# A change to a kernel

A Trainium2 kernel in Tile. Each change is traced through the code before it is run; then its result is given, and at the end why.

## The inputs

From the reference program:

~~~python
kernel_name = 'mk_adaln_ffn_d1_seqx_r2_178a76'
~~~

The reference program's inputs, by name, type and shape:

~~~text
x: float32 [2, 2048, 512]
cond_1024: float32 [2, 512]
L0_cond_weight: float32 [512, 512]
L0_ffn_gate_w: float32 [2, 512]
L0_ffn_w1: float32 [2, 512, 2048]
L0_ffn_b1: float32 [2, 2048]
L0_ffn_w2: float32 [2, 2048, 512]
L0_ffn_b2: float32 [2, 512]
L0_ffn_sw1: float32 [512, 2048]
L0_ffn_sb1: float32 [2048]
L0_ffn_sw2: float32 [2048, 512]
L0_ffn_sb2: float32 [512]
~~~

## The kernel

This version passes the check below. Parts that the changes do not touch are left out, as marked.

~~~python
import math
from contextlib import ExitStack
import concourse.bass as bass
import concourse.tile as tile
from concourse import mybir
from concourse.bass import ts
from concourse._compat import with_exitstack
F32 = mybir.dt.float32
I32 = mybir.dt.int32
AF = mybir.ActivationFunctionType
ALU = mybir.AluOpType
@with_exitstack
def kernel_body(
    ctx: ExitStack,
    tc: tile.TileContext,
    xT: bass.AP,
    x: bass.AP,
    condT: bass.AP,
    cw: bass.AP,
    gate: bass.AP,
    w1: bass.AP,
    w2: bass.AP,
# ... lines 23 to 27 left out
):
    nc = tc.nc
    P = 128
    D, N = xT.shape
    B = condT.shape[2]
    E = gate.shape[0]
    H = sw1.shape[1]
    assert E == 2
    KD = D // P
    K2 = KD // 2
    T = 512
    NT = N // T
    TPB = NT // B
    NB = N // P
    HC = H // P
    H2 = HC // 2
    GC = 4
    NG = H // (GC * P)
    U = 2 * T
    NU = N // U
    NLARGE = NU - 1
    MID = NLARGE * U
    MID2 = MID + T
    SMALL = MID2 + 2 * P
    NSMALL = 3
    L = SMALL + NSMALL * P
    NS = L // P
    SCALE = 1.0 / math.sqrt(D)
    EPS = 1e-8
    TIE = 2.0 ** -25
# ... lines 58 to 60 left out
    const = ctx.enter_context(tc.tile_pool(name="const", bufs=1))
    wpool = ctx.enter_context(tc.tile_pool(name="wpool", bufs=3))
    work = ctx.enter_context(tc.tile_pool(name="work", bufs=1))
    dram = ctx.enter_context(tc.tile_pool(name="dram", bufs=1, space=bass.MemoryType.DRAM))
    psum = ctx.enter_context(tc.tile_pool(name="psum", bufs=4, space=bass.MemoryType.PSUM))
    def bank(tag, name):
        return psum.tile([P, T], F32, tag=tag, name=name)
    def io(name, shape=None):
        return work.tile(shape or [P, D], F32, tag="io", name=name, bufs=4)
    zs_all = work.tile([P, 7, K2, T], F32, tag="zs", name="zs_all")
    B11, T1, T2, T4, B21, B22, B12 = range(7)
    def zslot(i, W=T):
        return zs_all[:, i].rearrange("p k w -> p (k w)")[:, : K2 * W].rearrange("p (k w) -> p k w", k=K2)
    zD = dram.tile([N + P, D], F32, name="zD")
    zTD = [dram.tile([P, KD, U], F32, name=f"zTD{u}") for u in range(NU)]
    accD = dram.tile([N + P, D], F32, name="accD")
    s1S = dram.tile([1, H2, P, 4, K2, P], F32, name="s1S")
    s2S = dram.tile([1, 4, P, H2, D // 2], F32, name="s2S")
    s1E = dram.tile([E, H2, P, 4, K2, P], F32, name="s1E")
    s2E = dram.tile([E, 4, P, H2, D // 2], F32, name="s2E")
    H4 = H2 // 2
    LV, MV = ("A11", "A12", "A22", "S1", "S2", "S3", "S4"), ("a11", "S2", "S3", "S1", "a22", "a12", "S4")
    w2S = dram.tile([1, 7, P, 7, H4, P], F32, name="w2S")
    w2E = dram.tile([E, 7, P, 7, H4, P], F32, name="w2E")
    zeroR = dram.tile([E, D], F32, name="zeroR")
    zeroC = dram.tile([E, P, KD], F32, name="zeroC")
    cond_sb = const.tile([P, KD, B], F32, name="cond_sb")
    nc.sync.dma_start(cond_sb, condT)
    cw_sb = wpool.tile([P, KD, D], F32, tag="w2", name="cw_sb")
# ... lines 90 to 92 left out
    def load_xT(u):
        xt[u] = work.tile([P, KD, U], F32, tag=f"h{u % 2}", name=f"xt{u}")
        for t in range(2):
            nc.sync.dma_start(xt[u][:, :, ts(t, T)], xT_v[:, :, u * U + t * T : u * U + (t + 1) * T])
    xt[0] = work.tile([P, KD, U], F32, tag="h0", name="xt0")
# ... lines 98 to 102 left out
    b1_sb = const.tile([P, E + 1, HC], F32, name="b1_sb")
    nc.scalar.dma_start(b1_sb, b1T.rearrange("e p c -> p e c"))
    gate_sb = wpool.tile([P, E, D], F32, tag="w1", name="gate_sb")
    nc.scalar.dma_start(gate_sb, gate.unsqueeze(0).to_broadcast([P, E, D]))
    b2_sb = wpool.tile([P, D], F32, tag="w1", name="b2_sb")
    nc.scalar.dma_start(b2_sb[: E + 1, :], b2)
    ident = const.tile([P, P], F32, name="ident")
# ... lines 110 to 114 left out
    before = const.tile([P, P], F32, name="before")
# ... lines 116 to 120 left out
    ones = const.tile([P, P], F32, name="ones")
# ... lines 122 to 126 left out
    tok_i = const.tile([P, NB], I32, name="tok_i")
    nc.gpsimd.iota(tok_i, pattern=[[P, NB]], base=0, channel_multiplier=1)
    tok_f = const.tile([P, NB], F32, name="tok_f")
    nc.vector.tensor_copy(tok_f, tok_i)
    col_i = const.tile([P, P], I32, name="col_i")
    nc.gpsimd.iota(col_i, pattern=[[1, P]], base=0, channel_multiplier=0)
    col_f = const.tile([P, P], F32, name="col_f")
    nc.vector.tensor_copy(col_f, col_i)
    pad_f = const.tile([P, 1], F32, name="pad_f")
    nc.vector.tensor_scalar(pad_f, tok_f[:, :1], float(N + 1), None, add)
    def sums(o, a11, a12, a21, a22):
        s1, s2, s3, s4 = o
        nc.vector.tensor_add(s1, a21, a22)
        nc.vector.tensor_sub(s2, s1, a11)
        nc.vector.tensor_sub(s3, a11, a21)
        nc.vector.tensor_sub(s4, a12, s2)
    ys = const.tile([P, KD, B], F32, name="ys")
    nc.vector.tensor_scalar_mul(ys, cond_sb, SCALE)
    cws = work.tile([P, B, KD, D], F32, tag="O", name="cws")
    def modulate(b):
        for k in range(KD):
            nc.vector.tensor_scalar_mul(cws[:, b, k, :], cw_sb[:, k, :], ys[:, k, b : b + 1])
    def halves(w):
        return [w[:, j * K2 : (j + 1) * K2, i * K2 * P : (i + 1) * K2 * P] for i in range(2) for j in range(2)]
    def sums0(b, tile):
        sums([tile[:, i] for i in range(4)], *halves(cws[:, b]))
        return tile
    modulate(0)
    cwS = {0: sums0(0, wpool.tile([P, 4, K2, K2 * P], F32, tag="w2", name="cwS0"))}
    ys2 = const.tile([P, KD, B], F32, name="ys2")
    nc.vector.tensor_mul(ys2, ys, ys)
    cw2 = wpool.tile([P, KD, D], F32, tag="w2", name="cw2")
    for k in range(KD):
        nc.scalar.activation(cw2[:, k, :], cw_sb[:, k, :], AF.Square)
    dd = const.tile([P, KD, B], F32, name="dd")
    bsum = const.tile([P, KD], F32, name="bsum")
    def modulation_parts():
        var = const.tile([P, KD, B], F32, name="var")
# ... lines 165 to 167 left out
        vr = work.tile([P, D], F32, tag="zrow", name="vr", bufs=2)
# ... lines 169 to 174 left out
        root = const.tile([P, KD, B], F32, name="root")
        nc.scalar.activation(root, var, AF.Sqrt)
        d0 = const.tile([P, KD, B], F32, name="d0")
        nc.vector.reciprocal(d0, root)
        nt = const.tile([P, KD, B], F32, name="nt")
# ... lines 180 to 185 left out
        for o in range(KD):
            nc.tensor.matmul(
                pb[:, o : o + 1], b2_sb[: E + 1, ts(o, P)], ones[: E + 1, :1], start=True, stop=True
            )
        nc.vector.tensor_copy(bsum, pb[:, :KD])
        yield
    modulation = modulation_parts()
    gdiff = work.tile([P, D], F32, tag="zrow", name="gdiff", bufs=2)
    def job1(e, c):
        r = work.tile([P, KD, 2, P], F32, tag="cr", name="r1", bufs=2)
        for i in range(2):
            nc.gpsimd.dma_start(
                r[:, :, i, :], w1[e][:, ts(c + i * H2, P)].rearrange("(k p) h -> p k h", p=P)
            )
        def make():
            o = work.tile([P, 4, K2, P], F32, tag="cs", name="o1", bufs=2)
            lo, hi = slice(0, K2), slice(K2, KD)
            sums([o[:, i] for i in range(4)], r[:, lo, 0], r[:, hi, 0], r[:, lo, 1], r[:, hi, 1])
            nc.gpsimd.dma_start(s1E[e, c], o)
        return make
    def job2(src, dst, c, eng):
        r = work.tile([P, 2, D], F32, tag="cr", name="r2", bufs=2)
        eng.dma_start(r, src.rearrange("(i c p) d -> c p i d", p=P, i=2)[c])
        def make():
            o = work.tile([P, 4, D // 2], F32, tag="cs", name="o2", bufs=2)
            lo, hi = slice(0, D // 2), slice(D // 2, D)
            sums([o[:, i] for i in range(4)], r[:, 0, lo], r[:, 1, lo], r[:, 0, hi], r[:, 1, hi])
            nc.gpsimd.dma_start(dst.rearrange("s p c d -> c p s d")[c], o)
        return make
    def split_twice(src, q, dst, tiles, stored=None, store=None, then=None):
        r, S, Y = tiles()
        nc.gpsimd.dma_start(r, src.rearrange("(j k q p) d -> q p (j k) d", p=P, q=H4, k=2)[q])
        if stored is not None:
            for k in range(2):
                nc.gpsimd.dma_start(S[:, :, k], stored.rearrange("s p (k q) d -> q k p s d", q=H4)[q, k])
        yield
        half = slice(0, D // 2), slice(D // 2, D)
        if stored is None:
            sums(
                [S[:, i] for i in range(4)],
                r[:, 0:2, half[0]], r[:, 2:4, half[0]], r[:, 0:2, half[1]], r[:, 2:4, half[1]],
            )
            for k in range(2):
                nc.gpsimd.dma_start(store.rearrange("s p (k q) d -> q k p s d", q=H4)[q, k], S[:, :, k])
            yield
        def group(l0, n, x, y):
            out = dst[l0 : l0 + n].rearrange("l p m q d -> q m p l d")[q]
            s2_, s3_, s1_, s4_ = (y[:, :, i] for i in range(4))
            sums((s1_, s2_, s3_, s4_), x(0, 0), x(1, 0), x(0, 1), x(1, 1))
            for i, m in enumerate(("S2", "S3", "S1", "S4")):
                nc.gpsimd.dma_start(out[MV.index(m)], y[:, :, i])
            for m, k, c in (("a11", 0, 0), ("a22", 1, 1), ("a12", 1, 0)):
                nc.gpsimd.dma_start(out[MV.index(m)], x(k, c))
        group(3, 4, lambda k, m: S[:, :, k, ts(m, P)], Y)
        yield
        y = work.tile([P, 2, 4, P], F32, tag="cs", name="yr", bufs=2)
        rj = r.rearrange("p (j k) d -> p j k d", k=2)
        group(0, 2, lambda k, m: rj[:, :, k, ts(m, P)], y)
        y2 = work.tile([P, 1, 4, P], F32, tag="cs", name="yr2", bufs=2)
        group(2, 1, lambda k, m: rj[:, 1:2, k, D // 2 + m * P : D // 2 + (m + 1) * P], y2)
        yield
        if then:
            then(r)
            yield
    part = {}
    rb1 = const.tile([P, E, HC], F32, name="rb1")
    nc.vector.tensor_scalar_max(rb1, b1_sb[:, :E, :], 0.0)
    zero_late = []
    def zeros_add(e, q, r):
        if q == 0:
            part[e] = work.tile([P, D], F32, tag="zrow", name=f"part{e}", bufs=2)
        for i in range(4):
            s = rb1[:, e, i * H4 + q : i * H4 + q + 1]
            if q == 0 and i == 0:
                nc.vector.tensor_scalar_mul(part[e], r[:, i, :], s)
            else:
                nc.vector.scalar_tensor_tensor(part[e], r[:, i, :], s, part[e], ALU.mult, add)
        if q == H4 - 1:
            zero_late.append(lambda: zeros_end(e))
    def zeros_end(e):
        pc = bank("pa", f"pcr{e}")
        nc.tensor.matmul(pc[:1, :D], ones[:, :1], part[e], start=True, stop=True)
        row = io(f"crow{e}")
        nc.vector.tensor_copy(row[:1, :], pc[:1, :D])
        nc.gpsimd.dma_start(zeroR[1 - e].unsqueeze(0), row[:1, :])
        pc = bank("pa", f"pcc{e}")
        for o in range(KD):
            nc.tensor.matmul(pc[:, o : o + 1], part[e][:, ts(o, P)], ones[:, :1], start=True, stop=True)
        col = const.tile([P, KD], F32, name=f"ccol{e}")
        nc.vector.tensor_copy(col, pc[:, :KD])
        nc.gpsimd.dma_start(zeroC[1 - e], col)
    class Jobs:
        def __init__(self, jobs):
            self.jobs, self.make = jobs, None
        def step(self):
            make, self.make = self.make, (self.jobs.pop(0)() if self.jobs else None)
            if make:
                make()
    shared_jobs = Jobs([lambda c=c: job2(sw2, s2S[0], c, nc.sync) for c in range(H2)])
    expert_jobs = Jobs([lambda e=e, c=c: job1(e, c) for e in range(E) for c in range(H2)])
    def job_tiles(r):
        def tiles():
            a = [wpool.tile([P, 4 * D], F32, tag="w2", name=f"job{i}") for i in range(3)]
            return (
                a[0].rearrange("p (i d) -> p i d", i=4),
                a[1].rearrange("p (s k d) -> p s k d", s=4, k=2),
                a[2].rearrange("p (l m d) -> p l m d", l=4, m=4),
            )
        return tiles
    def z_tiles():
        flat = zs_all.rearrange("p s k w -> p (s k w)")
        n = 4 * D
        at = [flat[:, (1 + 2 * i) * n // 2 : (3 + 2 * i) * n // 2] for i in range(3)]
        return (
            at[0].rearrange("p (i d) -> p i d", i=4),
            at[1].rearrange("p (s k d) -> p s k d", s=4, k=2),
            at[2].rearrange("p (l m d) -> p l m d", l=4, m=4),
        )
    def shared_split():
        for q in range(H4):
            yield from split_twice(sw2, q, w2S[0], z_tiles, stored=s2S[0])
    def expert_split():
        for e in range(E):
            for q in range(H4):
                yield from split_twice(
                    w2[e], q, w2E[e], job_tiles(q), store=s2E[e], then=lambda r: zeros_add(e, q, r)
                )
    shared_split, expert_split = shared_split(), expert_split()
    def split_step(which):
        for f in zero_late[:]:
            zero_late.remove(f)
            f()
        next(which, None)
    score = const.tile([P, NB], F32, name="score")
    mask = const.tile([P, NB], F32, name="mask")
    zt = {}
    def rows_of(u, j, tag="pa"):
        pt = bank(tag, f"pt{u}_{j}")
        for k in range(KD):
            nc.tensor.transpose(pt[:, ts(k, P)], zt[u][:, k, ts(j, P)], ident)
        zr = io(f"zr{u}_{j}")
        nc.scalar.copy(zr, pt)
        junk = work.tile([P, D], F32, tag="zp", name=f"junk{u}_{j}")
        c = u * (U // P) + j
        nc.vector.scalar_tensor_tensor(
            junk, zr, 1.0, gdiff, ALU.mult, ALU.mult, accum_out=score[:, c : c + 1],
        )
        nc.gpsimd.dma_start(zD[ts(c, P), :], zr)
    def z_sums(W=T):
        z = [zslot(i, W) for i in range(7)]
        nc.vector.tensor_sub(z[T1], z[B12], z[B11])
        nc.vector.tensor_sub(z[T2], z[B22], z[T1])
        nc.vector.tensor_sub(z[B12], z[B22], z[B12])
        nc.vector.tensor_sub(z[T4], z[B21], z[T2])
    def load_z(u):
        for slot, k, t in ((B11, 0, 0), (B21, K2, 0), (B22, K2, T), (B12, 0, T)):
            nc.gpsimd.dma_start(zslot(slot), zTD[u][:, k : k + K2, t : t + T])
    lo, hi, t0, t1 = slice(0, K2), slice(K2, KD), slice(0, T), slice(T, U)
    def z_unit(u):
        b = u * U // (N // B)
        x_ = xt[u]
        z_ = zt[u] = work.tile([P, KD, U], F32, tag=f"h{2 + u % 2}", name=f"zt{u}")
        rows = list(range(U // P)) if u > 0 else []
        a11, a12, a21, a22 = halves(cws[:, b])
        s1, s2, s3, s4 = (cwS[b][:, i] for i in range(4))
        x11, x12, x21, x22 = x_[:, lo, t0], x_[:, lo, t1], x_[:, hi, t0], x_[:, hi, t1]
        x1, x2, x4 = (
            work.tile([P, K2, T], F32, tag=tag, name=f"x{i}_{u}", bufs=2)
# ... lines 354 to 368 left out
        def temps(tag):
            return [work.tile([P, T], F32, tag=tag, name=f"z{tag}{u}_{i}", bufs=2) for i in range(K2)]
        def scaled(o, i, k):
            nc.scalar.mul(o, i, dd[:, k, b : b + 1])
        c1, u2, u3 = temps("s1"), temps("u2"), temps("u3")
# ... lines 374 to 403 left out
        if u == 1:
            cwS[1] = sums0(1, wpool.tile([P, 4, K2, K2 * P], F32, tag="w2", name="cwS1"))
# ... lines 406 to 425 left out
    def small(name, shape=None, dtype=F32):
        return const.tile(shape or [P, 1], dtype, name=name)
    def sort_parts():
# ... lines 429 to 470 left out
        NPC = NLARGE + 2 + NSMALL
# ... lines 472 to 479 left out
        yield
        def step(acc, r, at, by, name):
            jump = small(name, [P, NB])
            nc.vector.tensor_scalar(jump, r, at, by, ALU.is_ge, ALU.mult)
            nc.vector.tensor_add(acc, acc, jump)
        def line(name, of, by, plus):
            v = small(name)
            nc.vector.tensor_scalar(v, of, by, plus, ALU.mult, add)
            return v
# ... lines 489 to 493 left out
        by = line("by0", ua, -1.0, float(MID + T))
        nc.vector.tensor_sub(by, by, tb)
        step(pos0, r0, ua, by, "j0")
        at = small("at1")
# ... lines 498 to 502 left out
        at = line("at2", ua, -1.0, float(MID))
# ... lines 504 to 517 left out
        lo = small("lo", [P, NB])
        nc.vector.tensor_copy(lo, lo_i)
        hi = small("hi", [P, NB])
# ... lines 521 to 526 left out
        G = 4
# ... lines 528 to 551 left out
        box["idx"] = idx
        yield
    sort = sort_parts()
    late = []
    def begin_late(n):
        for i in range(min(n, len(late))):
            if not isinstance(late[i], list):
                late[i] = [late[i]()]
    def run_late(n, ahead=2):
        begin_late(n)
        for _ in range(min(n, len(late))):
            late.pop(0)[0]()
        begin_late(ahead)
    def unit(name, W, src, bias, row, hooks, after):
        V = 2 * W
        def half_bank(tag, name):
            return bank(tag, name)[:, :W]
        weights, a2, d2, ws, split = src
        h11, h22, h21, h12 = (
            work.tile([P, H2, W], F32, tag=f"h{i}", name=f"h{i}{name}") for i in range(4)
        )
        last = None
        ws = list(ws) + [weights(c) for c in range(len(ws), 2)]
        for c in range(H2):
            if c == 0:
                ws[0][1]()
            if c + 1 < H2:
                ws[c + 1][1]()
            if len(ws) < min(c + 3, H2):
                ws.append(weights(c + 2))
            w = ws[c][0]
            def product(ps, wi, zi, start, stop, w=w):
                for k in range(K2):
                    nc.tensor.matmul(
                        ps, w[:, wi + k, :], zslot(zi, W)[:, k, :],
                        start=(start and k == 0), stop=(stop and k == K2 - 1),
                        skip_group_check=not start,
                    )
            def temp(tag):
                return work.tile([P, W], F32, tag=tag, name=f"{tag}{name}_{c}", bufs=2)
            def relu(o, i, half, c=c):
                hc = c + half * H2
                nc.scalar.activation(o, i, AF.Relu, bias=bias[:, hc : hc + 1], scale=1.0)
            s1, u2, u3 = temp("s1"), temp("u2"), temp("u3")
# ... lines 596 to 604 left out
            relu(h11[:, c, :], p1, 0)
            for f in hooks.get(("in", c), ()):
                f()
            p7 = half_bank("pa", f"p7{name}_{c}")
            product(p7, 10, B12, True, True)
            nc.vector.tensor_add(u3, p7, u2)
            p5 = half_bank("po", f"p5{name}_{c}")
            product(p5, 6, T1, True, True)
            nc.vector.tensor_add(h22[:, c, :], p5, u3)
            relu(h22[:, c, :], h22[:, c, :], 1)
            p4 = half_bank("pa", f"p4{name}_{c}")
            product(p4, 4, T4, True, True)
            nc.vector.tensor_add(h21[:, c, :], p4, u3)
            relu(h21[:, c, :], h21[:, c, :], 1)
            def last(c=c, p5=p5, u2=u2, product=product, relu=relu):
                product(p5, 12, B22, False, True)
                nc.vector.tensor_add(h12[:, c, :], p5, u2)
                relu(h12[:, c, :], h12[:, c, :], 0)
            if c > 0:
                run_late(2)
            for f in hooks.get(c, ()):
                f()
        last()
        run_late(len(late))
        o_t = work.tile([P, KD, V], F32, tag="O", name=f"o{name}")
        lo, hi, t0, t1 = slice(0, K2), slice(K2, KD), slice(0, W), slice(W, V)
        o11, o12, o21, o22 = o_t[:, lo, t0], o_t[:, lo, t1], o_t[:, hi, t0], o_t[:, hi, t1]
        def at(name):
            for f in hooks.get(name, ()):
                f()
        left, right = slice(0, D // 2), slice(D // 2, D)
        def layer2_once():
            def product(tag, j, wsrc, h, ps=None):
                w = wpool.tile([P, H2, D // 2], F32, tag="w2", name=f"w2{name}_{j}")
                nc.sync.dma_start(w, wsrc)
                start = ps is None
                if start:
                    ps = [half_bank(tag, f"q{j}{name}_{i}") for i in range(K2)]
# ... lines 643 to 648 left out
                return ps
            def block_sums(o, x0, x1):
                for c in range(0, H2, 2):
                    nc.vector.tensor_sub(o[:, c : c + 2, :], x0[:, c : c + 2, :], x1[:, c : c + 2, :])
            def tt(o, ps, v):
                for i in range(K2):
                    nc.vector.tensor_add(o[:, i], ps[i], v[:, i])
            def stt(o, ps, b, v):
                for i in range(K2):
                    nc.vector.scalar_tensor_tensor(o[:, i], ps[i], b[:, i : i + 1], v[:, i], add, add)
# ... lines 659 to 667 left out
            for i in range(K2):
                nc.scalar.activation(o11[:, i], q1[i], AF.Identity, bias=row[:, i : i + 1], scale=1.0)
            block_sums(h12, h22, h12)
            at("m1")
            block_sums(h22, h22, h11)
            q7 = product("pa", 7, d2(2), h12)
            block_sums(h21, h21, h22)
            q6 = product("po", 6, d2(1), h22)
            at("m2")
            tt(o21, q6, o22)
            nc.vector.tensor_add(o12, o12, o21)
            tt(o21, q7, o21)
            q5 = product("po", 5, d2(0), h11)
            at("m3")
            stt(o22, q5, row[:, K2:], o21)
            stt(o12, q5, row[:, :K2], o12)
            q4 = product("pa", 4, a2(1)[:, :, right], h21)
            at("m4")
            stt(o21, q4, row[:, K2:], o21)
        def layer2_twice():
            Q = W // 2
            c1, c2 = (work.tile([P, K2, W], F32, tag="cr", name=f"c{i}{name}", bufs=2) for i in range(2))
            def quarter(x):
                return x.rearrange("p k w -> p (k w)").rearrange("p (c q) -> p c q", q=Q)
            places = [quarter(zslot(i, W)) for i in range(7)] + [quarter(c1)]
            def difference(o, x0, x1):
                return [
                    lambda c=c: nc.vector.tensor_sub(o[:, c : c + 2, :], x0[:, c : c + 2, :], x1[:, c : c + 2, :])
                    for c in range(0, H2, 2)
                ]
            class Operand:
                def __init__(self, x, at):
                    left, right = slice(0, Q), slice(Q, W)
                    b11, b12, b21, b22 = x[:, :H4, left], x[:, :H4, right], x[:, H4:, left], x[:, H4:, right]
                    t1, t2, t4 = (places[i] for i in at[:3])
                    t3 = places[at[3]] if len(at) > 3 else b12
                    self.of = {"a11": b11, "S1": t1, "S2": t2, "S3": t3, "a22": t4, "a12": b21, "S4": b22}
                    self.sums = [
                        lambda: nc.vector.tensor_sub(t1, b12, b11),
                        lambda: nc.vector.tensor_sub(t2, b22, t1),
                        lambda: nc.vector.tensor_sub(t3, b22, b12),
                        lambda: nc.vector.tensor_sub(t4, b21, t2),
                    ]
            x1, x3, x2 = Operand(h11, (0, 1, 2, 3)), Operand(h22, (4, 5, 6, 7)), Operand(h21, (0, 1, 2, 3))
            x5, x7 = Operand(h11, (4, 5, 6, 7)), Operand(h12, (1, 2, 3))
            x6, x4 = Operand(h22, (4, 5, 6)), Operand(h21, (1, 2, 3))
            def plus(o, x, b=None):
                if b is None:
                    return [lambda: nc.vector.tensor_add(o, o, x)]
                return [
                    lambda i=i: nc.vector.scalar_tensor_tensor(
                        o[:, i], o[:, i], b[:, i : i + 1], x[:, i], add, add
                    )
                    for i in range(K2)
                ]
            def seven(step, l, x, o, fill):
                w = []
                for i, (m0, m1) in enumerate(((0, 4), (4, 7))):
                    t = wpool.tile([P, m1 - m0, H4, P], F32, tag="w2", name=f"w2{name}_{step}_{i}")
                    nc.sync.dma_start(t, split(LV.index(l))[:, m0 * H4 * P : m1 * H4 * P].rearrange(
                        "p (m c d) -> p m c d", c=H4, d=P))
                    w += [t[:, m] for m in range(m1 - m0)]
                o11, o12, o21, o22 = (o[:, i, j * Q : (j + 1) * Q] for i in range(2) for j in range(2))
                fill, n = list(fill), 0
                def product(m, tag=None, ps=None):
                    start = ps is None
                    if start:
                        ps = bank(tag, f"{m}{name}_{step}")[:, :Q]
                    for c in range(H4):
                        nc.tensor.matmul(
                            ps, w[MV.index(m)][:, c, :], x.of[m][:, c, :],
                            start=(start and c == 0), stop=(c == H4 - 1), skip_group_check=not start,
                        )
                    return ps
                def more():
                    nonlocal n
                    n += 1
                    upto = -(-len(fill) * n // 7)
                    for f in fill[len(done) : upto]:
                        f()
                        done.append(f)
                    at(("n", step, n))
                def temp(tag):
                    return work.tile([P, Q], F32, tag=tag, name=f"{tag}{name}_{step}", bufs=2)
                done = []
                s1, u2, u3 = temp("s1"), temp("u2"), temp("s1")
                p1 = product("a11", "po")
                nc.scalar.copy(s1, p1)
                more()
                p5 = product("S1", "po")
                more()
                p6 = product("S2", "pa")
                nc.vector.tensor_add(u2, p6, s1)
                more()
                p7 = product("S3", "pa")
                nc.vector.tensor_add(u3, p7, u2)
                nc.vector.tensor_add(o22, p5, u3)
                more()
                p4 = product("a22", "pa")
                nc.vector.tensor_add(o21, p4, u3)
                more()
                product("a12", ps=p1)
                nc.scalar.copy(o11, p1)
                more()
                product("S4", ps=p5)
                nc.vector.tensor_add(o12, p5, u2)
                more()
            at("m0")
            for f in x1.sums:
                f()
            rlo, rhi = row[:, :K2], row[:, K2:]
            seven(1, "A11", x1, o21, x3.sums)
            seven(3, "S4", x3, o12, difference(h11, h12, h11) + x2.sums)
            seven(2, "A12", x2, o11, difference(h12, h22, h12) + x5.sums)
            seven(5, "S1", x5, o22, difference(h22, h22, h11) + x7.sums)
            at("m2")
            seven(7, "S3", x7, c1, difference(h21, h21, h22) + x6.sums)
            seven(6, "S2", x6, c2, x4.sums + plus(o12, o22) + plus(o22, c1) + plus(o11, o21, rlo))
            at("m3")
            seven(4, "A22", x4, c2, plus(o21, c2) + plus(o12, o21, rlo)
                  + plus(o22, o21, rhi) + plus(o21, c1))
            at("m4")
            for f in plus(o21, c2, rhi):
                f()
        if split is None:
            layer2_once()
        else:
            layer2_twice()
        def put(j):
            then = after(j)
            def rest():
                pt = bank("pa", f"po{name}_{j}")
                for k in range(KD):
                    nc.tensor.transpose(pt[:, ts(k, P)], o_t[:, k, ts(j, P)], ident)
                then(pt)
            return rest
# ... lines 804 to 806 left out
    def piece(name, zt, n, load, bias, hooks, after):
        po = [bank("po", f"po{name}_{j}") for j in range(n // P)]
        prev = None
        def layer2(wt, h, g, thens=None):
            for j in range(n // P):
                for c in range(GC):
                    nc.tensor.matmul(
                        po[j], h[:, c, ts(j, P)], wt[:, c, :],
                        start=(g == 0 and c == 0), stop=(g == NG - 1 and c == GC - 1),
                    )
                if thens:
                    thens[j](po[j])
        for g in range(NG):
            wa, wb = load(g)
            h = work.tile([P, GC, T], F32, tag=f"h{g % 2}", name=f"h{name}_{g}")
# ... lines 822 to 839 left out
    def hosted(name, zt, load, bias, after):
        W = 2 * P
        po = []
        ws = [load(0, W)]
        def step(c):
            w = ws[c]
            if c + 1 < H2:
                ws.append(load(c + 1, W))
            if c == 0:
                po.append(bank("po", f"po{name}"))
            h = work.tile([P, 2, P], F32, tag="hs", name=f"h{name}_{c}", bufs=2)
            ph = bank("pa", f"ph{name}_{c}")
            for i in range(2):
                for k in range(KD):
                    nc.tensor.matmul(
                        ph[:, ts(i, P)], w[:, k * W + i * P : k * W + (i + 1) * P], zt[:, k, :],
                        start=(k == 0), stop=(k == KD - 1),
                    )
            for i in range(2):
                hc = 2 * c + i
                nc.scalar.activation(
                    h[:, i, :], ph[:, ts(i, P)], AF.Relu, bias=bias[:, hc : hc + 1], scale=1.0
                )
            def second():
                for i in range(2):
                    at = KD * W + i * D
                    nc.tensor.matmul(
                        po[0], h[:, i, :], w[:, at : at + D],
                        start=(c == 0 and i == 0), stop=(c == H2 - 1 and i == 1),
                    )
                if c == H2 - 1:
                    after(0)(po[0])
            box[name] = second
        hooks = {("in", c): [lambda c=c: step(c)] for c in range(H2)}
        hooks.update({c: [lambda: box.pop(name)()] for c in range(H2)})
        return hooks
    def shared_after(u):
        def after(j):
            c = u * (U // P) + j
            xr = io(f"xr{c}")
            nc.gpsimd.dma_start(xr, x[ts(c, P), :])
            def then(pt):
                nc.vector.tensor_add(xr, pt, xr)
                nc.gpsimd.dma_start(accD[ts(c, P), :], xr)
            return then
        return after
    def stored(a1, d1, name):
        def weights(c):
            w = wpool.tile([P, 14, P], F32, tag="w1", name=f"w1{name}_{c}")
            nc.sync.dma_start(w[:, 0:4, :], a1(c))
            nc.sync.dma_start(w[:, 4:6, :], a1(c + H2)[:, K2:, :])
            nc.sync.dma_start(w[:, 6:14, :], d1(c))
            return w, lambda: None
        return weights
    def shared_a1(c):
        return sw1[:, ts(c, P)].rearrange("(k p) h -> p k h", p=P)
    def made(c):
        w = wpool.tile([P, 14, P], F32, tag="w1", name=f"w1m_{c}")
        a21 = work.tile([P, K2, P], F32, tag="hs", name=f"a21_{c}", bufs=2)
        nc.sync.dma_start(w[:, 0:4, :], shared_a1(c))
        nc.sync.dma_start(w[:, 4:6, :], shared_a1(c + H2)[:, K2:, :])
        nc.sync.dma_start(a21, shared_a1(c + H2)[:, :K2, :])
        def make():
            sums([w[:, 6 + 2 * i : 8 + 2 * i] for i in range(4)], w[:, 0:2], w[:, 2:4], a21, w[:, 4:6])
            nc.gpsimd.dma_start(s1S[0, c].rearrange("p s k h -> p (s k) h"), w[:, 6:14])
        return w, make
    def shared_weights(u):
        return made if u == 0 else stored(
            shared_a1, lambda c: s1S[0, c].rearrange("p s k h -> p (s k) h"), f"s{u}"
        )
    def shared_src(u, ws):
        return (
            shared_weights(u),
            lambda i: sw2.rearrange("(i c p) d -> i p c d", p=P, i=2)[i],
            lambda s: s2S[0, s],
            ws,
            (lambda l: w2S[0, l].rearrange("p m q d -> p (m q d)")) if u > 0 else None,
        )
    pieces = [(k * U, U) for k in range(NLARGE)] + [(MID, T), (MID2, 2 * P)]
    pieces += [(SMALL + j * P, P) for j in range(NSMALL)]
    def begin(k):
# ... lines 921 to 924 left out
        b1p = work.tile([P, HC], F32, tag="b1p", name=f"b1p{k}", bufs=3)
        nc.sync.dma_start(b1p, b1T[bass.ds(ev, 1), :, :].rearrange("e p c -> p (e c)"))
        if pieces[k][1] >= T:
            zero = work.tile([P, KD], F32, tag="zc", name=f"zc{k}", bufs=2)
            nc.sync.dma_start(zero, zeroC[bass.ds(ev, 1)].rearrange("e p k -> p (e k)"))
        else:
            zero = work.tile([P, D], F32, tag="zrow", name=f"zrow{k}", bufs=2)
            nc.sync.dma_start(zero, zeroR[bass.ds(ev, 1), :].to_broadcast([P, D]))
        return ev, b1p, zero
    def gather(r, c):
        nc.gpsimd.indirect_dma_start(
            out=r, out_offset=None, in_=zD[:, :],
            in_offset=bass.IndirectOffsetOnAxis(ap=box["idx"][:, c : c + 1], axis=0),
        )
    def turn(name, rows, to):
        for q in range(KD):
            pt = bank("pa", f"pst{name}_{q}")
            for j, r in enumerate(rows):
                nc.tensor.transpose(pt[:, ts(j, P)], r[:, ts(q, P)], ident)
            nc.scalar.copy(to(q), pt[:, : len(rows) * P])
    def prepare_unit(k):
        s0, n = pieces[k]
        W = n // 2
        slots = {(0, 0): B11, (1, 0): B21, (1, 1): B22, (0, 1): B12}
        def m0():
            rows = []
            for i in range(2):
                t = work.tile([P, 2, D], F32, tag="cs", name=f"rows{k}_{i}", bufs=2)
                rows += [t[:, 0], t[:, 1]]
            rows += [work.tile([P, D], F32, tag="u3", name=f"row{k}_{i}", bufs=2) for i in range(2)]
            rows += [io(f"zr{k}_{j}") for j in range(2)]
            rows = rows[: n // P]
            for j, r in enumerate(rows):
                gather(r, s0 // P + j)
            box["rows"] = rows
        def half(t):
            rows = box["rows"][t * (W // P) : (t + 1) * (W // P)]
            turn(f"{k}_{t}", rows, lambda q: zslot(slots[q // K2, t], W)[:, q % K2, :])
# ... lines 963 to 968 left out
    def prepare_rows(k, key, tile_of, at0, at1):
        s0, n = pieces[k]
        def first():
            zt = tile_of()
            rows = [io(f"zr{k}_{j}") for j in range(n // P)]
            for j, r in enumerate(rows):
                gather(r, s0 // P + j)
            box[key] = zt, rows, begin(k)
        def second():
            zt, rows, _ = box[key]
            turn(f"{k}", rows, lambda q: zt[:, q, :n])
        return {at0: [first], at1: [second]}
    def zp_tile():
        return work.tile([P, KD, 2 * P], F32, tag="zp", name="zp")
    def merge(*ds):
        out = {}
        for d in ds:
            for k, v in d.items():
                out.setdefault(k, []).extend(v)
        return out
    def routed_after(k, zero=None):
        def after(j):
            c = pieces[k][0] // P + j
            at = bass.IndirectOffsetOnAxis(ap=box["idx"][:, c : c + 1], axis=0)
            ar = io(f"ar{c}")
            nc.gpsimd.indirect_dma_start(out=ar, out_offset=None, in_=accD[:, :], in_offset=at)
            if zero is not None:
                nc.vector.tensor_add(ar, ar, zero)
            def then(pt):
                nc.vector.tensor_add(ar, pt, ar)
                nc.gpsimd.indirect_dma_start(out=out[:, :], out_offset=at, in_=ar, in_offset=None)
            return then
        return after
    LARGE, HALF, SMALLS = NLARGE, NLARGE + 1, NLARGE + 2
    def sort_step():
        next(sort, None)
    def routed_weights(k, ev):
        one = one_of(ev)
        return stored(
            lambda c: w1[one, :, ts(c, P)].rearrange("e (k p) h -> p (e k) h", p=P),
            lambda c: s1E[one, c].rearrange("e p s k h -> p (e s k) h"),
            f"r{k}",
        )
    def one_of(ev):
        return bass.ds(ev, 1)
    def first_weights(get):
        def do():
            weights = get()
            box["ws"] = [weights(c) for c in range(3)]
        return {"m2": [do]}
    def next_routed(k):
        return merge(prepare_unit(k), first_weights(lambda: routed_weights(k, box["b"][0])))
    def next_small(k, at0=("n", 3, 1), at1=("n", 4, 5)):
        return prepare_rows(k, "zp", zp_tile, at0, at1)
    box["ws"] = []
    for u in range(NU):
        if u == 0:
            shared_jobs.step()
            hooks = {c: [shared_jobs.step, sort_step] for c in range(H2)}
            hooks[0] = [shared_jobs.step, lambda: [rows_of(NU - 1, j) for j in range(4, U // P)]]
            hooks["in", 0] = [lambda: [rows_of(NU - 1, j) for j in range(4)]]
            def beside():
                sort_step()
                for _ in range(3):
                    next(shared_split, None)
                    expert_jobs.step()
            hooks.update({f"m{i}": [beside] for i in range(5)})
            hooks["m3"] = [beside, lambda: load_z(1)]
            hooks["m4"] = [lambda: z_sums()] + 5 * [expert_jobs.step] + [sort_step]
        else:
            hooks = {c: [lambda: split_step(expert_split)] for c in range(H2)}
            hooks.update({("in", c): [lambda: split_step(expert_split)] for c in range(H2)})
            if u == 1:
                hooks = merge(hooks, {c: [sort_step] for c in range(H2)})
        if 0 < u < NU - 1:
            hooks = merge(hooks, {
                ("n", 6, 7): [lambda: load_z(u + 1)],
                ("n", 4, 6): [lambda: z_sums()],
            })
        if u + 1 < NU:
            hooks = merge(hooks, first_weights(lambda: shared_weights(u + 1)))
        else:
            hooks = merge(hooks, next_routed(0), next_small(SMALLS))
        unit(f"s{u}", T, shared_src(u, box["ws"]), b1_sb[:, E, :], bsum, hooks, shared_after(u))
    def hosted_small(k):
        zp, _, (ev, b1s, zrow) = box["zp"]
        own = one_of(ev)
        def load(c, W):
            w = wpool.tile([P, KD * W + 2 * D], F32, tag="w2", name=f"ws{k}_{c}")
            nc.sync.dma_start(
                w[:, : KD * W].rearrange("p (k h) -> p k h", k=KD),
                w1[own, :, ts(c, W)].rearrange("e (k p) h -> p (e k) h", p=P),
            )
            nc.sync.dma_start(
                w[:, KD * W :].rearrange("p (c d) -> p c d", c=2),
                w2[own, ts(c, W), :].rearrange("e (c p) d -> p (e c) d", p=P),
            )
            return w
# ... lines 1067 to 1070 left out
        src = (
            routed_weights(k, ev),
            lambda j: w2.rearrange("e (i c p) d -> e i p c d", p=P, i=2)[one, j].rearrange(
                "e p c d -> p (e c) d"
            ),
            lambda s: s2E[one, s].rearrange("e p c d -> p (e c) d"),
# ... lines 1077 to 1087 left out
    zt, _, (ev, b1p, zrow) = box["zp"]
    one = one_of(ev)
    def load(g):
        a = work.tile([P, KD, GC * P], F32, tag=f"h{2 + g % 2}", name=f"w1l_{g}")
        nc.sync.dma_start(a, w1[one, :, ts(g, GC * P)].rearrange("e (k p) h -> p (e k) h", p=P))
        c = wpool.tile([P, GC, D], F32, tag="w2", name=f"w2l_{g}")
        nc.sync.dma_start(c, w2[one, ts(g, GC * P), :].rearrange("e (c p) d -> p (e c) d", p=P))
        return a, c
    piece("l", zt, n, load, b1p, {}, routed_after(HALF, zrow))
    run_late(len(late))
def kernel(x, cond_1024, L0_cond_weight, L0_ffn_gate_w, L0_ffn_w1, L0_ffn_b1,
# ... lines 1099 to 1103 left out
    B, S, D = a["x"].shape
    P = 128
    KD = D // P
    E, H = a["L0_ffn_b1"].shape
    def rows_to_partitions(m):
        return m.reshape(m.shape[0], -1, P).transpose(2, 1, 0)
# ... lines 1110 to 1126 left out
    for name, v in ins:
        v = np.ascontiguousarray(v)
        arrays[name] = v
        args.append(nc.dram_tensor(name, v.shape, mybir.dt.from_np(v.dtype), kind="ExternalInput").ap())
    args.append(nc.dram_tensor("out", (B * S + P, D), F32, kind="ExternalOutput").ap())
# ... lines 1132 to 1137 left out
~~~

## The check

Each version is built for the chip and then run in the instruction-level simulator with its race detector on. The run must end, and the outputs must be finite and agree with the reference within bounds. A version can fail by a data race, a semaphore race, a deadlock, NaN or inf, wrong values, a read of memory that it has not written, or a refusal by the build. The simulator fills memory that was never written with NaN and refuses most reads of bytes that still belong to an earlier tile. Tile gives a tile its slot at its first write; tiles of one tag take their slots in the order in which the code first writes them, while other ready work may be reordered; a deadlock over slots is found when the kernel is built.

## Change 1, to the kernel above

~~~diff
--- before.py
+++ after.py
@@ -203,32 +203,13 @@
             sums([o[:, i] for i in range(4)], r[:, lo, 0], r[:, hi, 0], r[:, lo, 1], r[:, hi, 1])
             nc.gpsimd.dma_start(s1E[e, c], o)
         return make
-    def job2(src, dst, c, eng):
-        r = work.tile([P, 2, D], F32, tag="cr", name="r2", bufs=2)
-        eng.dma_start(r, src.rearrange("(i c p) d -> c p i d", p=P, i=2)[c])
-        def make():
-            o = work.tile([P, 4, D // 2], F32, tag="cs", name="o2", bufs=2)
-            lo, hi = slice(0, D // 2), slice(D // 2, D)
-            sums([o[:, i] for i in range(4)], r[:, 0, lo], r[:, 1, lo], r[:, 0, hi], r[:, 1, hi])
-            nc.gpsimd.dma_start(dst.rearrange("s p c d -> c p s d")[c], o)
-        return make
-    def split_twice(src, q, dst, tiles, stored=None, store=None, then=None):
-        r, S, Y = tiles()
-        nc.gpsimd.dma_start(r, src.rearrange("(j k q p) d -> q p (j k) d", p=P, q=H4, k=2)[q])
-        if stored is not None:
-            for k in range(2):
-                nc.gpsimd.dma_start(S[:, :, k], stored.rearrange("s p (k q) d -> q k p s d", q=H4)[q, k])
-        yield
-        half = slice(0, D // 2), slice(D // 2, D)
-        if stored is None:
-            sums(
-                [S[:, i] for i in range(4)],
-                r[:, 0:2, half[0]], r[:, 2:4, half[0]], r[:, 0:2, half[1]], r[:, 2:4, half[1]],
-            )
-            for k in range(2):
-                nc.gpsimd.dma_start(store.rearrange("s p (k q) d -> q k p s d", q=H4)[q, k], S[:, :, k])
-            yield
-        def group(l0, n, x, y):
+    def split_twice(todo):
+        def load(src, q, *_):
+            r, S, Y = (wpool.tile([P, 4 * D], F32, tag="w2", name=f"job{i}") for i in range(3))
+            r = r.rearrange("p (i d) -> p i d", i=4)
+            nc.gpsimd.dma_start(r, src.rearrange("(j k q p) d -> q p (j k) d", p=P, q=H4, k=2)[q])
+            return r, S.rearrange("p (s k d) -> p s k d", s=4, k=2), Y.rearrange("p (l m d) -> p l m d", l=4, m=4)
+        def group(dst, q, l0, n, x, y):
             out = dst[l0 : l0 + n].rearrange("l p m q d -> q m p l d")[q]
             s2_, s3_, s1_, s4_ = (y[:, :, i] for i in range(4))
             sums((s1_, s2_, s3_, s4_), x(0, 0), x(1, 0), x(0, 1), x(1, 1))
@@ -236,16 +217,27 @@
                 nc.gpsimd.dma_start(out[MV.index(m)], y[:, :, i])
             for m, k, c in (("a11", 0, 0), ("a22", 1, 1), ("a12", 1, 0)):
                 nc.gpsimd.dma_start(out[MV.index(m)], x(k, c))
-        group(3, 4, lambda k, m: S[:, :, k, ts(m, P)], Y)
+        held = load(*todo[0])
         yield
-        y = work.tile([P, 2, 4, P], F32, tag="cs", name="yr", bufs=2)
-        rj = r.rearrange("p (j k) d -> p j k d", k=2)
-        group(0, 2, lambda k, m: rj[:, :, k, ts(m, P)], y)
-        y2 = work.tile([P, 1, 4, P], F32, tag="cs", name="yr2", bufs=2)
-        group(2, 1, lambda k, m: rj[:, 1:2, k, D // 2 + m * P : D // 2 + (m + 1) * P], y2)
-        yield
-        if then:
-            then(r)
+        a, b = slice(0, D // 2), slice(D // 2, D)
+        for i, (src, q, dst, store, then) in enumerate(todo):
+            r, S, Y = held
+            sums([S[:, i] for i in range(4)], r[:, 0:2, a], r[:, 2:4, a], r[:, 0:2, b], r[:, 2:4, b])
+            if store is not None:
+                for k in range(2):
+                    nc.gpsimd.dma_start(store.rearrange("s p (k q) d -> q k p s d", q=H4)[q, k], S[:, :, k])
+            yield
+            group(dst, q, 3, 4, lambda k, m: S[:, :, k, ts(m, P)], Y)
+            yield
+            y = work.tile([P, 2, 4, P], F32, tag="cs", name="yr", bufs=2)
+            rj = r.rearrange("p (j k) d -> p j k d", k=2)
+            group(dst, q, 0, 2, lambda k, m: rj[:, :, k, ts(m, P)], y)
+            y2 = work.tile([P, 1, 4, P], F32, tag="cs", name="yr2", bufs=2)
+            group(dst, q, 2, 1, lambda k, m: rj[:, 1:2, k, D // 2 + m * P : D // 2 + (m + 1) * P], y2)
+            if then:
+                then(q, r)
+            if i + 1 < len(todo):
+                held = load(*todo[i + 1])
             yield
     part = {}
     rb1 = const.tile([P, E, HC], F32, name="rb1")
@@ -277,45 +269,26 @@
     class Jobs:
         def __init__(self, jobs):
             self.jobs, self.make = jobs, None
-        def step(self):
-            make, self.make = self.make, (self.jobs.pop(0)() if self.jobs else None)
+        def step(self, more=True):
+            make, self.make = self.make, (self.jobs.pop(0)() if self.jobs and more else None)
             if make:
                 make()
-    shared_jobs = Jobs([lambda c=c: job2(sw2, s2S[0], c, nc.sync) for c in range(H2)])
     expert_jobs = Jobs([lambda e=e, c=c: job1(e, c) for e in range(E) for c in range(H2)])
-    def job_tiles(r):
-        def tiles():
-            a = [wpool.tile([P, 4 * D], F32, tag="w2", name=f"job{i}") for i in range(3)]
-            return (
-                a[0].rearrange("p (i d) -> p i d", i=4),
-                a[1].rearrange("p (s k d) -> p s k d", s=4, k=2),
-                a[2].rearrange("p (l m d) -> p l m d", l=4, m=4),
-            )
-        return tiles
-    def z_tiles():
-        flat = zs_all.rearrange("p s k w -> p (s k w)")
-        n = 4 * D
-        at = [flat[:, (1 + 2 * i) * n // 2 : (3 + 2 * i) * n // 2] for i in range(3)]
-        return (
-            at[0].rearrange("p (i d) -> p i d", i=4),
-            at[1].rearrange("p (s k d) -> p s k d", s=4, k=2),
-            at[2].rearrange("p (l m d) -> p l m d", l=4, m=4),
-        )
-    def shared_split():
-        for q in range(H4):
-            yield from split_twice(sw2, q, w2S[0], z_tiles, stored=s2S[0])
-    def expert_split():
-        for e in range(E):
-            for q in range(H4):
-                yield from split_twice(
-                    w2[e], q, w2E[e], job_tiles(q), store=s2E[e], then=lambda r: zeros_add(e, q, r)
-                )
-    shared_split, expert_split = shared_split(), expert_split()
-    def split_step(which):
-        for f in zero_late[:]:
-            zero_late.remove(f)
-            f()
-        next(which, None)
+    split_jobs = [(sw2, q, w2S[0], None, None) for q in range(H4)]
+    for e in range(E):
+        split_jobs += [
+            (w2[e], q, w2E[e], s2E[e], lambda q, r, e=e: zeros_add(e, q, r)) for q in range(H4)
+        ]
+    def split_hooks(n):
+        steps = split_twice([split_jobs.pop(0) for _ in range(n)])
+        def step():
+            for f in zero_late[:]:
+                zero_late.remove(f)
+                f()
+            next(steps, None)
+        hooks = {c: [step] for c in range(H2 - 1)}
+        hooks.update({("in", c): [step] for c in range(H2 - 1)})
+        return hooks
     score = const.tile([P, NB], F32, name="score")
     mask = const.tile([P, NB], F32, name="mask")
     zt = {}
@@ -570,6 +543,25 @@
         h11, h22, h21, h12 = (
             work.tile([P, H2, W], F32, tag=f"h{i}", name=f"h{i}{name}") for i in range(4)
         )
+        Q = W // 2
+        def quarter(x):
+            return x.rearrange("p k w -> p (k w)").rearrange("p (c q) -> p c q", q=Q)
+        places = [quarter(zslot(i, W)) for i in range(7)]
+        class Operand:
+            def __init__(self, x, at):
+                left, right = slice(0, Q), slice(Q, W)
+                b11, b12, b21, b22 = x[:, :H4, left], x[:, :H4, right], x[:, H4:, left], x[:, H4:, right]
+                t1, t2, t4 = (places[i] for i in at[:3])
+                t3 = places[at[3]] if len(at) > 3 else b12
+                self.of = {"a11": b11, "S1": t1, "S2": t2, "S3": t3, "a22": t4, "a12": b21, "S4": b22}
+                self.sums = [
+                    lambda: nc.vector.tensor_sub(t1, b12, b11),
+                    lambda: nc.vector.tensor_sub(t2, b22, t1),
+                    lambda: nc.vector.tensor_sub(t3, b22, b12),
+                    lambda: nc.vector.tensor_sub(t4, b21, t2),
+                ]
+        if split is not None:
+            x1 = Operand(h11, (0, 1, 2, 3))
         last = None
         ws = list(ws) + [weights(c) for c in range(len(ws), 2)]
         for c in range(H2):
@@ -623,6 +615,9 @@
             if c > 0:
                 run_late(2)
             for f in hooks.get(c, ()):
+                f()
+        if split is not None:
+            for f in x1.sums:
                 f()
         last()
         run_late(len(late))
@@ -685,30 +680,14 @@
             at("m4")
             stt(o21, q4, row[:, K2:], o21)
         def layer2_twice():
-            Q = W // 2
             c1, c2 = (work.tile([P, K2, W], F32, tag="cr", name=f"c{i}{name}", bufs=2) for i in range(2))
-            def quarter(x):
-                return x.rearrange("p k w -> p (k w)").rearrange("p (c q) -> p c q", q=Q)
-            places = [quarter(zslot(i, W)) for i in range(7)] + [quarter(c1)]
+            places.append(quarter(c1))
             def difference(o, x0, x1):
                 return [
                     lambda c=c: nc.vector.tensor_sub(o[:, c : c + 2, :], x0[:, c : c + 2, :], x1[:, c : c + 2, :])
                     for c in range(0, H2, 2)
                 ]
-            class Operand:
-                def __init__(self, x, at):
-                    left, right = slice(0, Q), slice(Q, W)
-                    b11, b12, b21, b22 = x[:, :H4, left], x[:, :H4, right], x[:, H4:, left], x[:, H4:, right]
-                    t1, t2, t4 = (places[i] for i in at[:3])
-                    t3 = places[at[3]] if len(at) > 3 else b12
-                    self.of = {"a11": b11, "S1": t1, "S2": t2, "S3": t3, "a22": t4, "a12": b21, "S4": b22}
-                    self.sums = [
-                        lambda: nc.vector.tensor_sub(t1, b12, b11),
-                        lambda: nc.vector.tensor_sub(t2, b22, t1),
-                        lambda: nc.vector.tensor_sub(t3, b22, b12),
-                        lambda: nc.vector.tensor_sub(t4, b21, t2),
-                    ]
-            x1, x3, x2 = Operand(h11, (0, 1, 2, 3)), Operand(h22, (4, 5, 6, 7)), Operand(h21, (0, 1, 2, 3))
+            x3, x2 = Operand(h22, (4, 5, 6, 7)), Operand(h21, (0, 1, 2, 3))
             x5, x7 = Operand(h11, (4, 5, 6, 7)), Operand(h12, (1, 2, 3))
             x6, x4 = Operand(h22, (4, 5, 6)), Operand(h21, (1, 2, 3))
             def plus(o, x, b=None):
@@ -773,8 +752,6 @@
                 nc.vector.tensor_add(o12, p5, u2)
                 more()
             at("m0")
-            for f in x1.sums:
-                f()
             rlo, rhi = row[:, :K2], row[:, K2:]
             seven(1, "A11", x1, o21, x3.sums)
             seven(3, "S4", x3, o12, difference(h11, h12, h11) + x2.sums)
@@ -913,7 +890,7 @@
             lambda i: sw2.rearrange("(i c p) d -> i p c d", p=P, i=2)[i],
             lambda s: s2S[0, s],
             ws,
-            (lambda l: w2S[0, l].rearrange("p m q d -> p (m q d)")) if u > 0 else None,
+            lambda l: w2S[0, l].rearrange("p m q d -> p (m q d)"),
         )
     pieces = [(k * U, U) for k in range(NLARGE)] + [(MID, T), (MID2, 2 * P)]
     pieces += [(SMALL + j * P, P) for j in range(NSMALL)]
@@ -1022,25 +999,17 @@
         return prepare_rows(k, "zp", zp_tile, at0, at1)
     box["ws"] = []
     for u in range(NU):
+        hooks = split_hooks((4, 3, 3, 2)[u])
+        if u < 2:
+            hooks = merge(hooks, {c: [sort_step] for c in [*range(1, H2), "m2", "m4"]})
+        if u > 0:
+            hooks = merge(hooks, {c: [lambda c=c: expert_jobs.step(c < H2 - 2)] for c in range(H2 - 1)})
         if u == 0:
-            shared_jobs.step()
-            hooks = {c: [shared_jobs.step, sort_step] for c in range(H2)}
-            hooks[0] = [shared_jobs.step, lambda: [rows_of(NU - 1, j) for j in range(4, U // P)]]
-            hooks["in", 0] = [lambda: [rows_of(NU - 1, j) for j in range(4)]]
-            def beside():
-                sort_step()
-                for _ in range(3):
-                    next(shared_split, None)
-                    expert_jobs.step()
-            hooks.update({f"m{i}": [beside] for i in range(5)})
-            hooks["m3"] = [beside, lambda: load_z(1)]
-            hooks["m4"] = [lambda: z_sums()] + 5 * [expert_jobs.step] + [sort_step]
-        else:
-            hooks = {c: [lambda: split_step(expert_split)] for c in range(H2)}
-            hooks.update({("in", c): [lambda: split_step(expert_split)] for c in range(H2)})
-            if u == 1:
-                hooks = merge(hooks, {c: [sort_step] for c in range(H2)})
-        if 0 < u < NU - 1:
+            hooks = merge(hooks, {
+                ("in", 0): [lambda: [rows_of(NU - 1, j) for j in range(4)]],
+                0: [lambda: [rows_of(NU - 1, j) for j in range(4, U // P)]],
+            })
+        if u < NU - 1:
             hooks = merge(hooks, {
                 ("n", 6, 7): [lambda: load_z(u + 1)],
                 ("n", 4, 6): [lambda: z_sums()],
~~~

### Trace

1. Hunks in order.
   - `job2` is removed. `split_twice` becomes one generator over a `todo` list, touching tag `w2` (3 slots), `cs`, and DRAM `w2S`, `w2E`, `s2E`.
   - `Jobs.step` gains `more`. `job_tiles`, `z_tiles` and the two split generators go, and `split_jobs` and `split_hooks` arrive.
   - `places`, `Operand` and `x1` move to the head of `unit`. `x1.sums` moves from after `at("m0")` to before the final `last()`.
   - `places.append(quarter(c1))` is added in `layer2_twice`.
   - `shared_src` always returns a `split` lambda, so unit 0 takes `layer2_twice`.
   - The `u` loop gets new hooks for splitting, sorting, expert jobs, `load_z` and `z_sums`.

2. Sizes. `pt[:, ts(k, P)]` over KD chunks in a [P, 512] bank, the four-way split and `(4, 3, 3, 2)[u]` fit D=512, KD=4, K2=2, H=2048, HC=16, H2=8, H4=4, NU=4. `split_jobs` holds 4 + 2*4 = 12 entries, and 4+3+3+2 = 12, so every `pop(0)` finds one and none is left.

3. Are there enough steps? The generator needs one `next` for the first load and three per job: 13 for n=4, 10 for n=3, 7 for n=2. `split_hooks` gives c=0..6 under both `c` and `("in", c)`, 14 steps. In unit 0, step 13 falls on `("in", 6)`, so all four shared quarters have been issued before layer 2.

4. Does unit 0 read an unwritten `w2S`? Each q writes `dst[3:7]`, `dst[0:2]` and `dst[2:3]`, seven m entries each (four from `y`, three from `x`). Over q=0..3 that fills [7, P, 7, H4, P]. The first read is `split(LV.index(l))` in `seven(1, ...)`, traced afterwards on the sync queue. `w2S` is a pool tile, so Tile records the write-then-read dependency and supplies a completion wait, which is needed because the writes are on the gpsimd queue and the read on the sync queue, and DMAs on different queues do not order each other. `s2S` is now unwritten, but its reader `d2` is called only in `layer2_once`, which the shared units no longer enter.

5. Can `w2` deadlock? Order of first writes: job0 (the load), job1 (`S` in `sums`), job2 (`Y` in `group`), then job0 of the next job. The first job0's last accesses (the `group(..., 2, 1, ...)` DMAs and `then(q, r)`) precede `held = load(*todo[i + 1])`. `S` and `Y` are likewise read before their successors are written. Each is 2048 floats, 8 KiB, equal to `cwS0` and to the 4*4*128 weight tile of `seven`. Layer 2's tiles come after the last job, and splitting stops at c=6, so no job spans a unit.

6. Operand shapes. `S[:, i]` is [P, 2, 256], and so is `r[:, 0:2, a]`. `Y[:, :, i]` has four l entries of 128, matching `S[:, :, k, ts(m, P)]`. The new tensor operands are fp32 in SBUF. `load(src, q, *_)` accepts the five-tuple, and `e=e` binds the expert in the lambda.

7. Do the moved `x1.sums` overwrite live z slots? `Operand(h11, (0, 1, 2, 3))` writes slots 0..3, namely B11, T1, T2, T4. The outstanding `last()` for c=7 does `product(p5, 12, B22, False, True)`, slot 5. The printed T1 and T4 products of c=7 precede the sums; the products on lines 596-604 are not printed, but they sit earlier in the same body. Even there, Tile makes a vector write wait for TensorE reads of the same bytes. All `h11` chunks are written by `relu(h11[:, c, :], p1, 0)` in the loop, c=7 included, while `last` writes only `h12`. No stale read remains here.

8. Is `places[7]` there when asked for? `x1` uses indices up to 3 of a seven-entry list. `x3` asks for 7 after the `append`. The list is made afresh per `unit` call. `x1` is no longer assigned inside `layer2_twice`, so the closure reads the outer one. c1 is first written by `x3.sums` and c2 in `seven(6, ...)`: tag `cr`, two slots.

9. Can `cr` or `cs` be held by an expert job across layer 2? For u=1, c=0..5 pop six jobs, and c=6 passes `more=False` and only makes. Jobs 0..5, 6..11 and 12..15 are handled in units 1, 2, 3, and the last is made at c=4 of unit 3. Each `step` loads the new `r1` before making the old, two `cr` slots. `cs` holds `o1`, `yr`, `yr2` briefly, each sent out before its slot is reused. `s1E` is thus complete before `first_weights` reads it at `m2` of unit 3.

10. Next z in unit 0. `load_z(1)` at `("n", 6, 7)` writes slots 0, 4, 5, 6. x6 used 4, 5, 6, all of whose products are traced before the seventh `more()`, and x4 lies in 1, 2, 3. `z_sums` at `("n", 4, 6)` writes 1, 2, 3 and 6. By then products S1, S2, S3 and a22 of x4 are traced, and S4 reads `b22` of h21, outside zs. For u=0, 1, 2 both keys fire, since all use `layer2_twice`.

11. Zero sums. Expert 0 has q=0..2 in unit 1 and q=3 in unit 2. `zeros_end(0)` runs at step 5 of unit 2, before part1 is first written at step 7. Expert 1 ends at step 7 of unit 3, and its `zeros_end` runs at step 8. `zrow` has two slots: gdiff's last read is `rows_of` in unit 0, and the later `zrow` from `begin` at `("n", 3, 1)` follows both parts. `zeroC` and `zeroR` are written before the routed reads.

12. `rows_of(NU - 1, ...)` reads `zt[3]`, tag `h3`. The hooks stay at `("in", 0)` and 0. The call of the carried `last` is on an unprinted line, but this placement relative to it is unchanged. Sorting starts at c=1, after all scores are traced.

13. Does sorting finish? The old steps numbered 7 + 5 + 1 in unit 0 and 8 in unit 1, total 21. Now there are 7 + 2 in each of two units, total 18. The number of yields in `sort_parts` is left out, so whether `box["idx"]` is set within 18 cannot be counted. Its first use printed is the gather in unit 3. This stays a reservation, not a finding.

14. PSUM. Unit 0 now uses the banks as other twice-split units do. `seven` keeps p1 and p5 in separate `po` tiles, so the `start=True` of one cannot clear the other's written-bits, a hazard the Trainium skill's PSUM page describes for groups sharing a bank.

15. Weighing. No printed line yields a fault. The riskiest new access is unit 0's read of `w2S`, produced in the same unit; `hooks = {c: [step] for c in range(H2 - 1)}` with its `("in", c)` twin gives 14 steps for 13, which closes it. The moved sums are closed by `last` reading only B22. The forecast is a pass, with the unprinted sort length as the main doubt.

Verdict before the run: it passes the check (chance of passing: 82 in 100).

### Result

The version passed the check.

## Why change 1 passed

A near version deadlocked:

~~~text
DeadlockException: Deadlock detected!
Tile c1s1_2533 (needed by I-2851, InstTensorTensor from kernel.py::743) is waiting for a slot of tag 'cr' of pool 'work' (bufs=2); all of that tag's slots are held by c0s1_2532, r1_2472.
Tile w1s2_3_2981 (needed by I-2982, InstDMACopy from kernel.py::866) is waiting for a slot of tag 'w1' of pool 'wpool' (bufs=3); all of that tag's slots are held by w1s2_0_2750, w1s2_1_2754, w1s2_2_2758.
Tile job0_2957 (needed by I-2960, InstDMACopy from kernel.py::210) is waiting for a slot of tag 'w2' of pool 'wpool' (bufs=3); all of that tag's slots are held by w2s1_4_0_2876, w2s1_4_1_2878, w2s1_6_1_2819.
[cut]
~~~

From that version to this one:

~~~diff
--- before.py
+++ after.py
@@ -270,6 +270,6 @@
         def __init__(self, jobs):
             self.jobs, self.make = jobs, None
-        def step(self):
-            make, self.make = self.make, (self.jobs.pop(0)() if self.jobs else None)
+        def step(self, more=True):
+            make, self.make = self.make, (self.jobs.pop(0)() if self.jobs and more else None)
             if make:
                 make()
@@ -1001,8 +1001,8 @@
     for u in range(NU):
         hooks = split_hooks((4, 3, 3, 2)[u])
-        if u < 3:
-            hooks = merge(hooks, {c: [sort_step] for c in range(H2)})
+        if u < 2:
+            hooks = merge(hooks, {c: [sort_step] for c in [*range(1, H2), "m2", "m4"]})
         if u > 0:
-            hooks = merge(hooks, {c: [expert_jobs.step] for c in range(1, 7)})
+            hooks = merge(hooks, {c: [lambda c=c: expert_jobs.step(c < H2 - 2)] for c in range(H2 - 1)})
         if u == 0:
             hooks = merge(hooks, {
~~~

The tight place is tag `cr` of pool `work`, with two slots. Each `Jobs.step` loads a new `r1` before it makes the old one. `layer2_twice` needs both slots together: `c1` is `places[7]` for `x3`, and `c2` is first written in `seven(6, ...)` while `c1` is still due to be read by `plus(o22, c1)` and `plus(o21, c1)`. So no `r1` may be pending when `c2` is first written.

`expert_jobs.step(c < H2 - 2)` ensures this. With H2 = 8, c = 0..5 each load a job, and c = 6 passes False, so `more` stops the pop and the call only makes the last job. Its sums read `r1` and free the slot. Six jobs run in unit 1, six in unit 2 and four in unit 3, 16 in all.

The near version called `expert_jobs.step` at c = 1..6, always popping. The job loaded at c = 6 of unit 1 was not made until c = 1 of unit 2. Its message shows that: `c1s1_2533` waits while `c0s1_2532` and `r1_2472` hold both `cr` slots. The waits on `w1` and `w2` name unit 2's weights and job and likely follow from that stall. The rule comes from the message and the code: a tile keeps its slot until its last access, and here, with `tc.manual_schedule()` fixing each engine's order, that access, the vector engine's read of `r1`, was traced after the same engine's first write of the tile that needed the slot. The sort steps differ too, but the message names no sort tile among the holders of `cr`.

The trace in hindsight. Step 9 decided it: "c=6 passes `more=False` and only makes", with jobs 0..5, 6..11 and 12..15, all of which recount. Step 15 ranked the `w2S` read as the riskiest access; the near run shows the `cr` slots were the tighter place.

Step 13 is false: "7 + 5 + 1 in unit 0" and "total 21". `hooks["m4"]` replaced `beside`, so the most is 7 + 4 + 1 = 12, total 20. The new 18 is right.

Step 7 is false in "`last` writes only `h12`": it also accumulates into `p5` in PSUM; the z-slot argument stands.

Steps 7, 12 and 13 leaned on left-out lines. The pass settles for this check that 18 sort calls suffice. A chip run: not run.

To carry over. When pipelined load-then-make jobs share a pool tag with tiles of a later phase, count the slots at the phase boundary and, where the later phase needs every slot before the pending job would be made, check that the last step before it makes the pending job without loading another.
